# A change to a kernel

A Trainium2 kernel in raw Bass. Each change is traced through the code before it is run; then its result is given, and at the end why.

## The inputs

From the reference program:

~~~python
kernel_name = 'mk_flamingo_gated_d2_seqx_r4_99f862'
~~~

The reference program's inputs, by name, type and shape:

~~~text
x: float32 [4, 512, 512]
ctx_2048: float32 [4, 512, 512]
g_xattn: float32 [2]
g_ffn: float32 [2]
L0_ffn_w_gate: float32 [512, 8]
L0_ffn_wi_0: float32 [8, 512, 256]
L0_ffn_wi_1: float32 [8, 512, 256]
L0_ffn_wo: float32 [8, 256, 512]
L1_xattn_decay: float32 []
L1_xattn_W_in: float32 [512, 512]
L1_xattn_b_in: float32 [512]
L1_xattn_W_out: float32 [512, 512]
L1_xattn_b_out: float32 [512]
L1_xattn_gamma: float32 [512]
L1_xattn_beta: float32 [512]
L1_ffn_Wr: float32 [512, 64]
L1_ffn_router_bias: float32 [64]
L1_ffn_Wg: float32 [64, 512, 128]
L1_ffn_Wu: float32 [64, 512, 128]
L1_ffn_Wd: float32 [64, 128, 512]
L1_ffn_Sg: float32 [2, 512, 512]
L1_ffn_Su: float32 [2, 512, 512]
L1_ffn_Sd: float32 [2, 512, 512]
~~~

## The kernel

This version passes the check below. Parts that the changes do not touch are left out, as marked.

~~~python
from contextlib import ExitStack
import concourse.bass as bass
from concourse import mybir
F32 = mybir.dt.float32
F32R = mybir.dt.float32r
BF16 = mybir.dt.bfloat16
I32 = mybir.dt.int32
U32 = mybir.dt.uint32
ALU = mybir.AluOpType
ACT = mybir.ActivationFunctionType
AX = mybir.AxisListType
P = 128
B, SEQ, D = 4, 512, 512
TILES = B * SEQ // P
TPB = SEQ // P
DB = D // P
HEAD = 64
E0, M0 = 8, 256
# ... lines 19 to 34 left out
def need(eng, sem, value, alone=0):
    if not isinstance(value, int):
        if alone:
            eng.wait_ge(sem, alone)
        eng.wait_ge(sem, value)
    elif value > 0:
        eng.wait_ge(sem, value)
def row(t, k):
    if isinstance(k, int):
        return t[:, k, :]
    return t[:, bass.ds(k, 1), :].rearrange("p o d -> p (o d)")
def valid(*tiles, n=TILES):
    return all(not isinstance(k, int) or 0 <= k < n for k in tiles)
def steps(eng, step, n, ring, lead, tail):
    first, last = max(-(-lead // ring), -(-4 // ring)), (n - lead) // ring
# ... lines 50 to 56 left out
def build(nc, A, out):
    ctx = ExitStack()
    with ctx:
        def sb(name, shape, dt=F32, c=ctx, side=None):
            return c.enter_context(nc.sbuf_tensor(name, shape, dt, side=side))
        bank = [ctx.enter_context(nc.psum_tensor(f"bank{n}", [P, 512], F32)) for n in range(8)]
        x_sb = sb("x_sb", [P, TILES, D])
        ident = sb("ident", [P, P])
        identb = sb("identb", [P, P], BF16)
        onesb = sb("onesb", [P, P], BF16)
        before = sb("before", [P, P], BF16)
# ... lines 68 to 93 left out
        with arena0:
# ... lines 95 to 104 left out
            with held:
                T["zeros"] = sb("zeros", [P, XW], F32, held)
                T["chosen"] = sb("chosen", [P, 2, E0], BF16, held)
# ... lines 108 to 135 left out
def attention(nc, A, T):
    c = ExitStack()
    with c:
        def sb(name, shape, dt=F32):
            return c.enter_context(nc.sbuf_tensor(name, shape, dt))
        def sem(name):
            return c.enter_context(nc.semaphore(name))
        x_sb, bank = T["x_sb"], T["bank"]
        ident, identb, onesb, before = T["ident"], T["identb"], T["onesb"], T["before"]
        gates, iota_e, base0, rowid = T["gates"], T["iota_e"], T["base0"], T["rowid"]
        w01, wo0, s_w0, s_zero1 = T["w01"], T["wo0"], T["s_w0"], T["s_zero1"]
        zeros, chosen = T["zeros"], T["chosen"]
# ... lines 148 to 150 left out
        vT = sb("vT", [P, 2, 4, 3, HEAD])
        negmax = sb("negmax", [P, 2, 8], BF16)
        probs = T["win"][:].rearrange("p (s h) d -> p s h d", s=2)
        attn = sb("attn", [P, D])
        numer = sb("numer", [P, D])
        xnT = sb("xnT", [P, DB, P])
        bn = sb("bn", [P, 2, 6])
# ... lines 158 to 167 left out
        mask = sb("mask", [P, 2, E0], BF16)
# ... lines 169 to 178 left out
        crow = attn[0:1, :]
# ... lines 180 to 193 left out
        k_hi, k_lo, q_parts = (parts.enter_context(nc.sbuf_tensor(n, [P, 2, 2, D], F32R)) for n in ("k_hi", "k_lo", "q_parts"))
        parts.close()
        ctx_late = sb("ctx_late", [P, TILES - 4, D])
        s_xA, s_xB, s_small = sem("xA_loaded"), sem("xB_loaded"), sem("small_loaded")
# ... lines 198 to 202 left out
        q_hi_ready, q_split, recip_ready = sem("q_hi_ready"), sem("q_split"), sem("recip_ready")
# ... lines 204 to 211 left out
        lg_full, mask_ready, pos_full, pos_read = sem("lg_full"), sem("mask_ready"), sem("pos_full"), sem("pos_read")
        slot_ready = sem("slot_ready")
        scattered = T["scattered0"]
        pS, pO, pM, pT = bank[0:2], bank[2:6], bank[6], bank[7]
# ... lines 216 to 224 left out
        def load_k(eng, t, slot):
            at = A["ctx_2048"].rearrange("b (g h c) d -> (b g) h c d", h=2, c=HEAD)
            src = at[t] if isinstance(t, int) else at[bass.ds(t, 1)].rearrange("o h c d -> h (o c) d")
            for h in range(2):
                for half_ in range(2):
                    eng.dma_start(kd[half_ * HEAD:half_ * HEAD + HEAD, slot, h, :], src[h]).then_inc(kd_loaded[slot], 16)
        def load_v(eng, t, slot):
            src = A["ctx_by_column"][t] if isinstance(t, int) else \
# ... lines 233 to 241 left out
        def _(sp):
            sp.dma_start(x_sb[:, 0:NA, :], x_v[:, 0:NA, :]).then_inc(s_xA, 16)
# ... lines 244 to 249 left out
            sp.dma_start(x_sb[:, NA:, :], x_v[:, NA:, :]).then_inc(s_xB, 16)
# ... lines 251 to 259 left out
            def pick(t, u):
                return t[u] if isinstance(u, int) else t[bass.ds(u, 1)].rearrange("o r d -> (o r) d")
            def behind(u):
                at = [w01_v[:, u, :, 0:M0], w01_v[:, u, :, M0:2 * M0], wo0_v[:, u]] if isinstance(u, int) else [
# ... lines 264 to 267 left out
                for n in range(2):
                    chunk = t1[u * 2 + n] if isinstance(u, int) else \
# ... lines 270 to 272 left out
                chunk = sums[u] if isinstance(u, int) else sums[bass.ds(u, 1)].rearrange("o p r d -> p (o r) d")
# ... lines 274 to 300 left out
        def _(pool):
            nc.gpsimd.memset(ident[:], 0.0)
            nc.gpsimd.memset(onesb[:], 1.0)
# ... lines 304 to 307 left out
            nc.gpsimd.memset(chosen[:], 0.0)
# ... lines 309 to 313 left out
            nc.gpsimd.iota(iota_e[:], [[1, E1]], base=0, channel_multiplier=0, allow_small_or_imprecise_dtypes=True)
            nc.gpsimd.iota(base0[:], [[E0_STRIDE, E0]], base=0, channel_multiplier=0,
                           allow_small_or_imprecise_dtypes=True)
            nc.gpsimd.iota(T["base1"][:], [[CAP1, E1]], base=0, channel_multiplier=0,
                           allow_small_or_imprecise_dtypes=True)
            nc.gpsimd.iota(rowid[:], [[0, 1]], base=0, channel_multiplier=1, allow_small_or_imprecise_dtypes=True)
            pool.drain()
            nc.gpsimd.affine_select(ident[:], ident[:], [[-1, P]], ALU.not_equal, 1.0, base=0, channel_multiplier=1)
            nc.gpsimd.affine_select(flip, flip, [[1, P]], ALU.not_equal, 1.0, base=1 - P, channel_multiplier=1)
            nc.gpsimd.affine_select(before[:], onesb[:], [[1, P]], ALU.is_ge, 0.0, base=-1, channel_multiplier=-1)
            pool.drain()
            nc.gpsimd.tensor_copy(identb[:], ident[:])
            pool.drain()
            nc.gpsimd.engine_nop().then_inc(consts_ready, 1)
            def low_half(k, h):
                s = k % 2
                pool.wait_ge(k_hi_ready, k + 1)
                last = nc.gpsimd.tensor_tensor(k_lo[:, s, h, :], kd[:, s, h, :], k_hi[:, s, h, :], ALU.subtract)
                if h:
                    last.then_inc(k_lo_ready, 1)
            for i in range(-3, TILES + 3):
                if valid(i - 3):
                    pool.wait_ge(slot_ready, i - 2)
                    for k in range(2):
                        nc.gpsimd.indirect_dma_start(
                            T["tab0"], bass.IndirectOffsetOnAxis(T["slot0"][:, i - 3, k:k + 1], 0),
                            xn[:, (i - 3) % 2, :], None).then_inc(scattered[(i - 3) % 2], 16)
                if i == TILES + 2:
                    pool.wait_ge(pad_ready, 1)
                    for e in range(6, E0):
                        nc.gpsimd.indirect_dma_start(T["tab0"], bass.IndirectOffsetOnAxis(padrow[:, e:e + 1], 0),
                                                     zeros[:, 0:D], None).then_inc(T["s_padded_too"], 16)
                if valid(i + 2):
                    s = i % 2
                    need(pool, q_split, i + 2)
                    nc.gpsimd.tensor_scalar(q[:], x_sb[:, i + 2, :], ln1[:, s, 0:1], ln1[:, s, 1:2],
                                            ALU.mult, ALU.add).then_inc(q_ready, 1)
                if valid(i + 1):
# ... lines 352 to 359 stand in the diff
                if valid(i + 1):
                    low_half(i + 1, 1)
                cols = [n for n, k in enumerate((i - 1, i + 3)) if valid(k)]
                if cols:
                    a, z = cols[0], cols[-1] + 1
                    pool.wait_ge(var_ready, i + 4)
                    nc.gpsimd.tensor_tensor(rstd[:, a:z], ve[:, a:z], power[:, a:z], ALU.pow)
                    pool.drain()
                    for n, ln in ((0, ln2[:, (i - 1) % 2]), (1, ln1[:, (i + 3) % 2])):
                        if n in cols:
                            if n == 0:
                                need(pool, xn_ready, i - 2)
                            nc.gpsimd.tensor_copy(ln[:, 0:1], rstd[:, n:n + 1])
                            last = nc.gpsimd.tensor_scalar(ln[:, 1:2], mv[:, n, 0:1], rstd[:, n:n + 1], -1.0,
                                                           ALU.mult, ALU.mult)
                            if n == 0:
# ... lines 376 to 381 stand in the diff
            pe.wait_ge(s_small, SMALL)
            pe.wait_ge(crow_ready, 1)
            for j in range(TPB):
                last = nc.tensor.matmul(pM[:, j:j + 1], crow[0:1, j * P:j * P + P], ones[0:1, 0:1], start=True, stop=True)
            last.then_inc(col_full, 1)
            pe.wait_ge(col_ready, 1)
            nc.tensor.matmul(pM[:, 0:TPB], flip, ccol[:, 0, :], start=True, stop=True).then_inc(col_full, 1)
            pe.wait_ge(wsel_ready, 1)
            def weighted_context(tiles):
                for t in tiles:
                    if t in (0, 4):
                        pe.wait_ge(ctx_loaded[t // 4], 16 * (TILES - 4) if t else 64)
                    last = nc.tensor.matmul(pM[0:B, :], wsel[:, t // TPB, t % TPB, :], ctx_at[t],
                                            start=(t == 0), stop=(t == TILES - 1))
                if t == TILES - 1:
                    last.then_inc(ctx_summed, 1)
            def counts():
                nc.tensor.matmul(pS[0][:, 0:E0], onesb[:], mask[:, (TILES - 1) % 2, :], start=True, stop=False)
                nc.tensor.matmul(pS[0][:, 0:E0], onesb[:], chosen[:, (TILES - 1) % 2, :], start=False,
                                 stop=True).then_inc(cnt_full, 1)
            def weights_sum():
                for j in range(TPB):
                    last = nc.tensor.matmul(pS[1][:, 0:1], ccol[:, 1, j:j + 1].broadcast_to([P, P]), ones[:, 0:1],
                                            start=(j == 0), stop=(j == TPB - 1))
                last.then_inc(sum_full, 1)
            def context_columns():
                pe.wait_ge(urow_ready, 1)
                for n in range(DB):
                    last = nc.tensor.transpose(pM[:, n * B:n * B + B], urow[:, n * P:n * P + P], ident[0:B, 0:B])
                last.then_inc(uT_full, 1)
            def scores(i, s, sb_):
                for h in range(2):
                    need(pe, p_ready, i * 8 + (sb_ * 2 + h - 1))
                    for part in (k_hi, k_lo):
                        last = nc.tensor.matmul(pS[h][:], part[:, s, h, sb_ * P:sb_ * P + P], q_parts[:, s, h, :],
                                                start=(part is k_hi), stop=False)
                if sb_ == 3:
                    last.then_inc(qk_done, 1)
                if sb_ == 0:
                    need(pe, pm_read, i * 8 + 8)
                for h in range(2):
                    for t in range(4):
                        m = h * 4 + t
                        last = nc.tensor.matmul(pS[h][:, t * P:t * P + P],
                                                negmax[:, s, m:m + 1].broadcast_to([P, P]), identb[:],
                                                start=False, stop=(t == 3))
                    last.then_inc(s_full, 1)
            def values(k, s, sb_, h):
                need(pe, p_ready, k * 8 + (sb_ * 2 + h + 1))
                nc.tensor.matmul(pO[s * 2 + h][:], vT[:, s, sb_, h:h + 2, :].rearrange("p a c -> p (a c)"),
                                 probs[:, sb_ % 2, h, :], start=(sb_ == 0), stop=(sb_ == 3)).then_inc(p_used, 1)
            def rough(k, s, m):
                h, t = m // 4, m % 4
                need(pe, pm_read, k * 8 + m)
                nc.tensor.matmul(pM[:], q_parts[:, s, h, t * P:t * P + P], k_hi[:, s, h, :],
                                 start=True, stop=True).then_inc(pm_full, 1)
            def step(i, u, odd):
                s, o = odd, 1 - odd
                if valid(i):
                    need(pe, q_split, i + 1)
                    need(pe, k_lo_ready, i + 1)
# ... lines 443 to 458 stand in the diff
                        need(pe, po_read, i - 1)
                        pe.wait_ge(v_loaded[s], u * 32 + 32)
                    for h in range(2):
                        if b == 0 and valid(i - 1):
                            values(i - 1, o, 3, h)
                        if b > 0 and valid(i):
# ... lines 465 to 470 stand in the diff
                            need(pe, k_hi_ready, i + 2)
                        rough(i + 1, o, (0, 2, 4, 7)[b])
                    if isinstance(i, int) and (i, b) == (TILES, 1):
                        weighted_context(range(0, 2))
                    if isinstance(i, int) and (i, b) == (TILES, 3):
                        weighted_context(range(2, 6))
                    if isinstance(i, int) and (i, b) == (TILES + 1, 1):
                        weighted_context(range(9, 10))
                    if isinstance(i, int) and (i, b) == (TILES + 1, 3):
                        weighted_context(range(10, 13))
                    if b == 0 and valid(i - 2):
                        need(pe, pos_read, i - 2)
                        need(pe, xn_ready, i - 1)
                        for t in range(DB):
                            last = nc.tensor.transpose(pT[:, t * P:t * P + P], xn[:, s, t * P:t * P + P], ident[:])
                        last.then_inc(xnT_full, 1)
                    if b == 2 and valid(i - 2):
                        need(pe, xnT_ready, i - 1)
                        for d in range(DB):
                            last = nc.tensor.matmul(pT[:, 0:E0], xnT[:, d, :], wg[:, d, :],
                                                    start=(d == 0), stop=(d == DB - 1))
                        last.then_inc(lg_full, 1)
            steps(pe, step, TILES, 2, 2, 3)
            weighted_context(range(13, TILES))
            context_columns()
        @block.scalar
        def _(act):
            act.wait_ge(s_small, SMALL)
            nc.scalar.activation(decay[0:1, 1:2], decay[0:1, 0:1], ACT.Exp, scale=-1.0)
            nc.scalar.activation(gates[:], graw[:], ACT.Tanh).then_inc(gates_ready, 1)
            def step(i, u, odd):
                s, o = odd, 1 - odd
                for b in range(4):
                    if valid(i):
                        for h in range(2):
                            n = b * 2 + h
                            need(act, p_used, i * 8 + (n - 3))
                            need(act, s_full, i * 8 + (n + 1))
                            nc.scalar.activation(probs[:, b % 2, h, :], pS[h][:], ACT.Exp,
                                                 scale=1.0 / HEAD).then_inc(p_ready, 1)
                    if b == 0 and valid(i - 1):
                        need(act, x1_ready, i - 1)
                        need(act, p_used, i * 8)
                        nc.scalar.copy(attn[0:HEAD, :], pO[o * 2][HEAD:P, :])
                        nc.scalar.copy(attn[HEAD:P, :], pO[o * 2 + 1][0:HEAD, :]).then_inc(sums_ready, 1)
                    if b == 1 and valid(i - 1):
                        for h in range(2):
                            hp = slice(HEAD * h, HEAD * h + HEAD)
                            last = nc.scalar.activation(numer[hp, :], pO[o * 2 + h][hp, :], ACT.Copy, scale=gates[hp, 0:1])
                        last.then_inc(po_read, 1)
                    if b == 0 and valid(i - 2):
                        need(act, xnT_full, i - 1)
                        nc.scalar.copy(xnT[:].rearrange("p d t -> p (d t)"), pT[:]).then_inc(xnT_ready, 1)
                    if b == 3 and valid(i + 2):
                        need(act, qk_done, i + 1)
                        need(act, q_ready, i + 3)
                        for h in range(2):
                            hp = slice(HEAD * h, HEAD * h + HEAD)
                            last = nc.scalar.copy(q_parts[hp, s, h, :], q[hp, :])
                        last.then_inc(q_hi_ready, 1)
# ... lines 531 to 534 left out
                    if b == 3 and valid(i - 1):
# ... lines 536 to 538 left out
                        nc.scalar.activation(xn[:, o, :], row(x_sb, i - 1), ACT.Identity,
# ... lines 540 to 547 left out
        def _(dve):
            dve.wait_ge(consts_ready, 1)
            def state_weights():
# ... lines 551 to 553 left out
                nc.vector.reciprocal(kdec[:], decay[0:1, 2:3])
                dve.drain()
                nc.vector.tensor_tensor_scan(crow, kdec[:].broadcast_to([1, SEQ]), invt[:].broadcast_to([1, SEQ]),
                                             0.0, ALU.mult, ALU.add).then_inc(crow_ready, 1)
# ... lines 558 to 570 left out
                nc.vector.tensor_reduce(negmax[:, s, m:m + 1], pM[:], AX.X, ALU.max,
                                        negate=True).then_inc(pm_read, 1)
            def largest(k):
                need(dve, lg_full, k + 1)
                nc.vector.tensor_copy(logits[:], pT[:, 0:E0])
                dve.drain()
                nc.vector.max(m8[:], logits[:])
            def choose(k, s):
                dve.drain()
                nc.vector.max_index(i8[:], m8[:], logits[:])
                nc.vector.tensor_copy(row(T["top0"], k), m8[:, 0:2])
                dve.drain()
                nc.vector.tensor_copy(idxf[:], i8[:, 0:2])
                dve.drain()
                for c_ in range(2):
                    nc.vector.tensor_scalar(onehot[:, c_, :], iota_e[:, 0:E0], idxf[:, c_:c_ + 1], None, ALU.is_equal)
                dve.drain()
                nc.vector.tensor_tensor(mask[:, s, :], onehot[:, 0, :], onehot[:, 1, :],
                                        ALU.add).then_inc(mask_ready, 1)
            def place(k, s):
                need(dve, pos_full, k + 1)
                nc.vector.tensor_tensor(rows[:], pT[:, 0:E0], base0[:], ALU.add).then_inc(pos_read, 1)
                nc.vector.tensor_tensor(chosen[:, 1 - s, :], chosen[:, s, :], mask[:, s, :], ALU.add)
                dve.drain()
                for c_ in range(2):
                    nc.vector.tensor_tensor_reduce(out=junk[:, c_, :], in0=onehot[:, c_, :], in1=rows[:], scale=1.0,
                                                   scalar=0.0, op0=ALU.mult, op1=ALU.add,
                                                   accum_out=slotf[:, c_:c_ + 1])
                dve.drain()
                nc.vector.tensor_copy(row(T["slot0"], k), slotf[:]).then_inc(slot_ready, 1)
            def step(i, u, odd):
                s, o = odd, 1 - odd
                if isinstance(i, int) and i == NA - 3:
                    dve.wait_ge(s_xB, 16)
                cols = [n for n, k in enumerate((i - 1, i + 3)) if valid(k)]
                for m in range(8):
                    if m == 0 and valid(i - 3):
# ... lines 608 to 628 stand in the diff
                        dve.drain()
                        for n in cols:
                            nc.vector.bn_aggr(mv[:, n, :], bn[:, n, :])
                        dve.drain()
# ... lines 633 to 648 stand in the diff
                dve.drain()
                nc.vector.scalar_tensor_tensor(padf[:], cnt[:], rowid[:, 0:1], base0[:], ALU.add, ALU.add)
                nc.vector.tensor_scalar(nti[:], cnt[:], float(P - 1), None, ALU.add)
                dve.drain()
                nc.vector.tensor_copy(padrow[:], padf[:]).then_inc(pad_ready, 1)
                nc.vector.tensor_scalar(nti[:], nti[:], 7, None, ALU.logical_shift_right)
                dve.drain()
                nc.vector.tensor_copy(ntf[:], nti[:])
                dve.drain()
                nc.vector.tensor_tensor_scan(cum[:], ones[0:1, 0:E0], ntf[0:1, :], 0.0, ALU.mult, ALU.add)
                dve.drain()
                nc.vector.tensor_tensor(past, iota_i.unsqueeze(2).broadcast_to([1, L0_TILES, E0]),
                                        cum[:].unsqueeze(1).broadcast_to([1, L0_TILES, E0]), ALU.is_ge)
                dve.drain()
                nc.vector.tensor_reduce(texp[:], past, AX.X, ALU.add)
                dve.drain()
                nc.vector.tensor_tensor(past, past, ntf[0:1, :].unsqueeze(1).broadcast_to([1, L0_TILES, E0]), ALU.mult)
                dve.drain()
                nc.vector.tensor_reduce(tskip[:], past, AX.X, ALU.add)
                nc.vector.tensor_scalar(trow[:], texp[:], float(E0_STRIDE), None, ALU.mult)
                dve.drain()
                nc.vector.tensor_tensor(tskip[:], iota_i, tskip[:], ALU.subtract)
                dve.drain()
                nc.vector.scalar_tensor_tensor(trow[:], tskip[:], float(P), trow[:], ALU.mult, ALU.add)
                dve.drain()
                nc.vector.tensor_copy(T["tinfo"][0:1, :, 0], trow[:])
                nc.vector.tensor_scalar(T["tinfo"][0:1, :, 1], texp[:], float(E0 - 1), None, ALU.min)
            def rows_of_results():
                ge = big[:, 0:2 * TILES * (E0 - 1)].rearrange("p (t e) -> p t e", e=E0 - 1)
                shape = [P, 2 * TILES, E0 - 1]
                nc.vector.tensor_copy(slots, T["slot0"][:].rearrange("p t k -> p (t k)"))
                nc.vector.tensor_scalar(ntf[:], ntf[:], float(P), float(-E0_STRIDE), ALU.mult, ALU.add)
                dve.drain()
                nc.vector.tensor_tensor(ge, slots.unsqueeze(2).broadcast_to(shape),
                                        base0[:, 1:E0].unsqueeze(1).broadcast_to(shape), ALU.is_ge)
                dve.drain()
                nc.vector.tensor_tensor(ge, ge, ntf[:, 0:E0 - 1].unsqueeze(1).broadcast_to(shape), ALU.mult)
# ... lines 686 to 689 left out
            def summed_bias():
# ... lines 691 to 694 left out
                nc.vector.tensor_scalar(bin_col[:], bin_col[:], csum[:, 0:1], None, ALU.mult)
# ... lines 696 to 699 left out
def mixture0(nc, A, T):
    c = ExitStack()
    with c:
        def sb(name, shape, dt=F32):
            return c.enter_context(nc.sbuf_tensor(name, shape, dt))
        def sem(name):
            return c.enter_context(nc.semaphore(name))
# ... lines 707 to 735 left out
        def _(sp):
            def first_row(i):
                at = tinfo[0:1, i, 0:1] if isinstance(i, int) else \
                    tinfo[0:1, bass.ds(i, 1), 0:1].rearrange("p o d -> p (o d)")
                return sp.value_load(at, min_val=0, max_val=TAB0_ROWS - P)
            def step(i, u, q):
# ... lines 742 to 746 left out
                if isinstance(i, int) and i == 3:
# ... lines 748 to 764 left out
        def _(pool):
# ... lines 766 to 769 left out
            def step(i, u, q):
                e = expert(pool, tinfo, i)
                for m in range(MB):
                    need(pool, dn_hi_ready, i * MB + (m + 1))
                    nc.gpsimd.tensor_tensor(dn_lo[:, m, :], row(wo0, e * MB + m), dn_hi[:, m, :],
                                            ALU.subtract).then_inc(dn_lo_ready, 1)
            steps(pool, step, N, RING, 0, 0)
        @block.tensor
        def _(pe):
            def step(i, u, q):
# ... lines 780 to 815 left out
                if isinstance(i, int) and i == -1:
# ... lines 817 to 826 left out
        def _(act):
# ... lines 828 to 837 left out
            def step(i, u, q):
# ... lines 839 to 850 left out
                if valid(i, n=N):
                    e = expert(act, tinfo, i)
                    for m in range(MB):
                        need(act, y_full if m == MB - 1 else dn_used, i)
                        nc.scalar.copy(dn_hi[:, m, :], row(wo0, e * MB + m)).then_inc(dn_hi_ready, 1)
# ... lines 856 to 861 left out
        def _(dve):
            def split_up(i, e, half):
                at = slice(half * HALF, half * HALF + HALF)
                need(dve, up_hi_ready, 2 * i + (half + 1))
                nc.vector.tensor_tensor(up_lo[:, at, :], blocks(w01, e * DB + half * HALF, HALF), up_hi[:, at, :],
                                        ALU.subtract).then_inc(up_lo_ready, 1)
            def step(i, u, q):
                s, o = q % 2, 1 - q % 2
                if valid(i - 1, n=N):
# ... lines 871 to 875 left out
                    nc.vector.tensor_tensor(in_lo[:, o].rearrange("p m t -> p (m t)"), pI[o][:, 0:M0], hi,
                                            ALU.subtract).then_inc(inT_ready, 1)
                if valid(i + 1, n=N):
                    need(dve, x_hi_ready, i + 2)
                    nc.vector.tensor_tensor(x_lo[:, o].rearrange("p d t -> p (d t)"), pX[o][:],
                                            x_hi[:, o].rearrange("p d t -> p (d t)"), ALU.subtract).then_inc(x_lo_ready, 1)
                if isinstance(i, int) and i == -1:
# ... lines 883 to 888 left out
                if valid(i, n=N):
                    need(dve, g_ready, i + 1)
                    need(dve, inT_full, i - 1)
                    nc.vector.tensor_tensor(inter[:, s, :], act_g[:], pH[s][:, M0:2 * M0],
                                            ALU.mult).then_inc(in_ready, 1)
# ... lines 894 to 901 left out
def expert(eng, tinfo, i):
    at = tinfo[0:1, i, 1:2] if isinstance(i, int) else tinfo[0:1, bass.ds(i, 1), 1:2].rearrange("p o d -> p (o d)")
    return eng.value_load(at, min_val=0, max_val=E0 - 1)
def middle(nc, A, T):
    c = ExitStack()
    with c:
        def sb(name, shape, dt=F32):
            return c.enter_context(nc.sbuf_tensor(name, shape, dt))
        def sem(name):
            return c.enter_context(nc.semaphore(name))
        x_sb, bank, ident, onesb, before = T["x_sb"], T["bank"], T["ident"], T["onesb"], T["before"]
# ... lines 913 to 929 left out
        bn = sb("bn1", [P, TPB, 6])
# ... lines 931 to 940 left out
        mask = sb("mask1", [P, TPB, E1], BF16)
        chosen = T["chosen1"]
# ... lines 943 to 968 left out
        lg_full, mask_ready, pos_full, pos_read = (sem(n) for n in (
# ... lines 970 to 976 left out
        late_hidden = x_sb[:, 0:SharedExperts.CHUNKS, :]
# ... lines 978 to 985 left out
        def halves(g):
            if g == 0:
                return [(h, slice(h * SEQ // 2, (h + 1) * SEQ // 2)) for h in range(2)]
            return [(0, slice(0, SEQ))]
# ... lines 990 to 999 left out
        def split_weights(ops, eng, n):
            w, s = SPLITS[n]
            eng.wait_ge(hi_ready, n + 1)
            return ops.tensor_tensor(w_lo[:, NSH - 1 - s, w, :], stage[w][:, s, :], w_hi[:, s, w, :], ALU.subtract)
# ... lines 1004 to 1018 left out
        def _(pool):
# ... lines 1020 to 1040 left out
            def sum_up(n):
                inverse_std(stat(n - 1, 0))
                for j in range(TPB):
                    pool.wait_ge(y_ready, (n - 1) * TPB + j + 1)
                    nc.gpsimd.tensor_tensor(x_sb[:, n * TPB + j, :], x_sb[:, n * TPB + j, :], beta[:],
                                            ALU.add).then_inc(xb_ready, 1)
                inverse_std(stat(n - 1, 1))
            def keep_low(n):
                for j in range(TPB):
                    pool.wait_ge(fT_ready, TPB * n + j + 1)
                    cols = slice(j * P, j * P + P)
                    nc.gpsimd.tensor_tensor(flat_lo[:, :, cols], flatTt[:, j], flat_hi[:, :, cols],
                                            ALU.subtract).then_inc(fT_kept, 1)
# ... lines 1054 to 1079 left out
        def _(pe):
# ... lines 1081 to 1088 left out
            def mixed(j):
# ... lines 1090 to 1093 left out
                nc.tensor.matmul(x2_bank[j][:], ident[:], x_sb[:, j, :], start=True, stop=False)
# ... lines 1095 to 1112 left out
            def logit(g, j):
                need(pe, fT_ready, g * TPB + (j + 1))
                if j == 0:
                    need(pe, mask_ready, g)
# ... lines 1117 to 1120 left out
            def positions(g):
                need(pe, mask_ready, g + 1)
                need(pe, pos_read, g)
                for j in range(TPB):
                    nc.tensor.matmul(places_of(j), before[:], mask[:, j, :], start=True, stop=False)
                    for i in range(j):
                        nc.tensor.matmul(places_of(j), onesb[:], mask[:, i, :], start=False, stop=False)
                    last = nc.tensor.matmul(places_of(j), onesb[:], chosen[:], start=False, stop=True)
                last.then_inc(pos_full, 1)
# ... lines 1130 to 1145 left out
            def step(g):
                for half, cols in halves(g):
                    for n in range(SharedExperts.CHUNKS):
                        if with_shared(g):
# ... lines 1150 to 1153 left out
                            shared.up(pe, chunk(g, n, half), n, gate, up, cols, fresh=(half == 0 and n < 2), split=split)
# ... lines 1155 to 1185 left out
        def _(act):
# ... lines 1187 to 1204 left out
            def flat_tile(g, j):
                nc.scalar.activation(flat[:, j, 0:D], x_sb[:, g * TPB + j, :], ACT.Identity,
# ... lines 1207 to 1236 left out
            def step(g):
                for half, cols in halves(g):
                    for n in range(SharedExperts.CHUNKS):
                        if with_shared(g):
                            shared.gate(act, chunk(g, n, half), n, gate_up(g, n)[0], cols)
# ... lines 1242 to 1261 left out
        def _(dve):
            nc.vector.tensor_tensor(wtmp[:, 0, :], top0[:, :, 1], top0[:, :, 0], ALU.subtract).then_inc(wexp_ready, 1)
# ... lines 1264 to 1268 left out
            nc.vector.reciprocal(wtmp[:, 0, :], wtmp[:, 2, :])
            dve.drain()
            nc.vector.tensor_scalar(wmix[:, :, 0], wtmp[:, 0, :], gates[:, 2:3], None, ALU.mult)
            dve.drain()
            nc.vector.tensor_tensor(wmix[:, :, 1], wmix[:, :, 0], wtmp[:, 1, :], ALU.mult).then_inc(wexp_ready, 1)
# ... lines 1274 to 1276 left out
            def scale_beta():
                dve.wait_ge(affine_loaded, 32)
                nc.vector.tensor_scalar(beta[:], beta[:], gates[:, 1:2], None, ALU.mult).then_inc(beta_ready, 1)
            def choose(g):
# ... lines 1281 to 1289 left out
                nc.vector.tensor_tensor(wt1[:], m8[:, :, 0:TOP1], m8[:, :, 0:1].broadcast_to([P, TPB, TOP1]),
                                        ALU.subtract).then_inc(less_max, 1)
                dve.drain()
            def mark(g):
# ... lines 1294 to 1301 left out
                nc.vector.tensor_tensor(mask[:], pair[:, :, 0, :], pair[:, :, 1, :], ALU.add).then_inc(mask_ready, 1)
            def find(g):
                need(dve, pos_full, g + 1)
                nc.vector.tensor_tensor(junk[:].rearrange("p (j k) e -> p j k e", j=TPB), onehot[:],
                                        pC[:, 0:TPB * E1].rearrange("p (j e) -> p j e", j=TPB).unsqueeze(2).broadcast_to(
                                            [P, TPB, TOP1, E1]), ALU.mult).then_inc(pos_read, 1)
# ... lines 1308 to 1310 left out
            def place(g):
                nc.vector.tensor_scalar(drop[:], posf[:], float(CAP1), float(E1 * CAP1), ALU.is_ge, ALU.mult)
                nc.vector.scalar_tensor_tensor(by_tile(slotf), idxf[:], float(CAP1), by_tile(posf), ALU.mult, ALU.add)
# ... lines 1314 to 1318 left out
                nc.vector.reciprocal(wsum[:], wsum[:])
                dve.drain()
                nc.vector.tensor_scalar(wsum[:], wsum[:], gates[:, 3:4], None, ALU.mult)
                dve.drain()
                nc.vector.tensor_tensor(flat[:, :, D + 1 + TOP1:D + 1 + 2 * TOP1], wt1[:],
                                        wsum[:].unsqueeze(2).broadcast_to([P, TPB, TOP1]), ALU.mult)
                nc.vector.tensor_tensor(slot1[:], by_tile(slotf), by_tile(drop), ALU.add).then_inc(slot_ready, 1)
                for j in range(TPB):
                    nc.vector.tensor_tensor(chosen[:], chosen[:], mask[:, j, :], ALU.add)
                    dve.drain()
            def scale_and_bias(ln, ready):
                nc.vector.tensor_copy(ln[:, :, 0], rstd[:])
                nc.vector.scalar_tensor_tensor(ln[:, :, 1], mv[:, :, 0], -1.0, rstd[:], ALU.mult,
                                               ALU.mult).then_inc(ready, TPB)
            def measure(tiles=tuple(range(TPB))):
                dve.drain()
                for j in tiles:
                    nc.vector.bn_aggr(mv[:, j, :], bn[:, j, :])
# ... lines 1337 to 1344 left out
            def combine(g, j):
                t = (g + 1) * TPB + j
                dve.wait_ge(gathered[j], (g + 2) * 32)
                for k in range(2):
                    last = nc.vector.scalar_tensor_tensor(row(x_sb, t), y0[:, j, k, :], row(wmix, t)[:, k:k + 1],
                                                          row(x_sb, t), ALU.mult, ALU.add)
                    dve.drain()
                last.then_inc(x2_ready, 1)
            def spread(g, j):
                nc.vector.bn_stats(bn[:, j, :], row(x_sb, (g + 1) * TPB + j))
            def attend(g):
                rooted(stat(g, 1))
                nc.vector.tensor_scalar(rstd[:], rstd[:], gates[:, 1:2], None, ALU.mult)
                for j in range(TPB):
                    nc.vector.scalar_tensor_tensor(z[:, j, :], z[:, j, :], mv[:, j, 0:1], gamma[:],
                                                   ALU.subtract, ALU.mult)
            def attended(g):
                dve.drain()
                for j in range(TPB):
                    t = (g + 1) * TPB + j
                    dve.wait_ge(xb_ready, t - TPB + 1)
                    nc.vector.scalar_tensor_tensor(row(x_sb, t), z[:, j, :], rstd[:, j:j + 1], row(x_sb, t),
                                                   ALU.mult, ALU.add).then_inc(x3_ready, 1)
            def keep(j):
                cols = slice(j * P, j * P + P)
# ... lines 1370 to 1375 left out
                nc.vector.tensor_tensor(flat_lo[:, :, cols], exact, flat_hi[:, :, cols], ALU.subtract).then_inc(fT_kept, 1)
            def mix_in(a):
# ... lines 1378 to 1380 left out
                for j in tiles:
# ... lines 1382 to 1384 left out
                    nc.vector.bn_stats(bn[:, j, :], x2_bank[j][:])
# ... lines 1386 to 1389 left out
                for j in tiles:
                    dve.wait_ge(summary_ready, 1)
                    nc.vector.scalar_tensor_tensor(z[:, j, :], x2_bank[j][:], rstd[:, j:j + 1], summary[:, 0, :],
                                                   ALU.mult, ALU.add).then_inc(y_made, 1)
                dve.drain()
                for j in tiles:
                    nc.vector.bn_stats(bn[:, j, :], z[:, j, :])
            def attend_to(a):
                tiles = (a, a + 1)
                statistics(first_stat(a, 1), tiles)
                nc.vector.tensor_scalar(rstd[:, a:a + 2], rstd[:, a:a + 2], gates[:, 1:2], None, ALU.mult)
                for j in tiles:
                    nc.vector.scalar_tensor_tensor(z[:, j, :], z[:, j, :], mv[:, j, 0:1], gamma[:],
                                                   ALU.subtract, ALU.mult)
            def take_in(a):
                tiles = (a, a + 1)
                dve.drain()
                for j in tiles:
                    dve.wait_ge(x2b_full, j + 1)
                    nc.vector.scalar_tensor_tensor(x_sb[:, j, :], z[:, j, :], rstd[:, j:j + 1], x2_bank[j][:],
                                                   ALU.mult, ALU.add).then_inc(x3_ready, 1)
# ... lines 1411 to 1413 left out
                for j in tiles:
                    nc.vector.bn_stats(bn[:, j, :], x_sb[:, j, :])
# ... lines 1416 to 1420 left out
                nc.vector.scalar_tensor_tensor(lnf[:, a:a + 2, 1], mv[:, a:a + 2, 0], -1.0, rstd[:, a:a + 2],
                                               ALU.mult, ALU.mult).then_inc(lnf_ready, 2)
# ... lines 1423 to 1426 left out
            def made(g):
# ... lines 1428 to 1432 left out
                for j in range(TPB):
                    t = (g + 1) * TPB + j
                    nc.vector.scalar_tensor_tensor(z[:, j, :], row(x_sb, t), rstd[:, j:j + 1], summary[:, g + 1, :],
                                                   ALU.mult, ALU.add).then_inc(y_ready, 1)
            def summed(g):
                dve.drain()
                for j in range(TPB):
                    nc.vector.bn_stats(bn[:, j, :], z[:, j, :])
# ... lines 1441 to 1539 left out
        def _(sp):
# ... lines 1541 to 1553 left out
            def store(g, ready, value):
                tiles = slice(g * TPB, g * TPB + TPB)
                sp.wait_ge(ready, value)
                sp.dma_start(T["out_rows"].rearrange("(t p) d -> p t d", p=P)[:, tiles, :],
                             x_sb[:, tiles, :]).then_inc(T["out_begun"], 16)
# ... lines 1559 to 1588 left out
def load_expert(sp, A, T, n, e):
    slot = expert_slot(T, n)
    for k, name in enumerate(("L1_ffn_Wg", "L1_ffn_Wu", "L1_ffn_Wd")):
        if isinstance(e, int):
# ... lines 1593 to 1596 left out
def experts(nc, A, T):
    c = ExitStack()
    with c:
        def sb(name, shape, dt=F32):
            return c.enter_context(nc.sbuf_tensor(name, shape, dt))
        def sem(name):
            return c.enter_context(nc.semaphore(name))
        bank, ident = T["bank"], T["ident"]
        x_sb, hidden, w_sd = T["x_sb"], T["hidden"], T["w_sd"]
# ... lines 1606 to 1665 left out
        def _(pool):
            pool.wait_ge(T["out_begun"], 16 * B)
            for e in range(E1):
                if e == JOIN:
                    pool.wait_ge(back_read, LATE)
                    pool.wait_ge(added[e % SUMS], entries(e) - 16)
                    nc.gpsimd.dma_start(T["out_rows"].rearrange("(t p) d -> p t d", p=P)[:, FIRST_LATE:FIRST_LATE + LATE, :],
                                        x_sb[:, FIRST_LATE:FIRST_LATE + LATE, :],
# ... lines 1674 to 1742 left out
        def _(dve):
            for i in range(E1 + 1):
                s, o = i % 2, 1 - i % 2
                if i < E1:
                    dve.wait_ge(g_ready, i + 1)
                    need(dve, y_full, i - 1)
                    nc.vector.tensor_tensor(h[:, s, :], g[:, s, :], pH[s][:, CAP1:2 * CAP1], ALU.mult)
# ... lines 1750 to 1752 left out
                    nc.vector.tensor_tensor(h_lo[:, s, :], h[:, s, :], h_hi[:, s, :], ALU.subtract).then_inc(h_ready, 1)
                    dve.wait_ge(down_hi_ready, i + 1)
                    nc.vector.tensor_tensor(down_lo[:, s, :], slots[i % W_RING][:, 2, :], down_hi[:, s, :],
                                            ALU.subtract).then_inc(down_lo_ready, 1)
                    r, m = about[i % X_RING], i % META
                    nc.vector.scalar_tensor_tensor(match[:], r[:, 1:1 + TOP1], T["iota_e"][:, i:i + 1],
                                                   r[:, 1 + TOP1:1 + 2 * TOP1], ALU.is_equal, ALU.mult)
# ... lines 1760 to 1763 left out
                if i >= 1:
# ... lines 1765 to 1768 left out
                    nc.vector.tensor_scalar(y[:, (i - 1) % RING, :], pY[o][:], weight[:, m:m + 1], None,
                                            ALU.mult).then_inc(y_ready, 1)
                if back_at(i - 1) and back_at(i - 1)[1] == CHUNKS - 1:
# ... lines 1772 to 1775 left out
                    nc.vector.tensor_scalar(x_sb[:, FIRST_LATE + j, :], pB[j % 2][:], T["gates"][:, 3:4], None,
                                            ALU.mult).then_inc(back_read, 1)
            dve.wait_ge(rest_loaded, 16)
            nc.vector.tensor_tensor(rest[:], rest[:], x_sb[:, TILES - TPB:, :], ALU.add).then_inc(rest_ready, 1)
class SharedExperts:
    CHUNKS = NSH * HSH // P
    def __init__(self, nc, T, c, tag):
# ... lines 1783 to 1785 left out
        self.up_full, self.g_ready, self.h_ready, self.y_full, self.y_read = (
            c.enter_context(nc.semaphore(f"sh_{s}_{tag}")) for s in ("up_full", "g_ready", "h_ready", "y_full", "y_read"))
    def up(self, pe, c, n, gate, up, cols, fresh, split=None):
        nc, T = self.nc, self.T
        s, at = n // (HSH // P), (n % (HSH // P)) * P
# ... lines 1791 to 1794 left out
        for k, out in ((1, up), (0, gate)):
            for part, (w, x) in enumerate(parts):
                if split and k == 0 and part == 2:
                    need(pe, *split)
                for d in range(DB):
                    wc = slice(d * HSH + at, d * HSH + at + P)
                    last = nc.tensor.matmul(out, w[:, k, wc], x[:, d, cols], start=(d == 0 and part == 0),
                                            stop=(d == DB - 1 and part == 2))
        last.then_inc(self.up_full, 1)
    def gate(self, act, c, n, gate, cols):
        need(act, self.up_full, c + 1)
        need(act, self.h_ready, c - 1)
        self.nc.scalar.activation(self.g[:, n % 2, cols], gate, ACT.Silu).then_inc(self.g_ready, 1)
    def product(self, dve, c, n, up, cols, h):
        need(dve, self.g_ready, c + 1)
        self.nc.vector.tensor_tensor(h[:, n, cols], self.g[:, n % 2, cols], up, ALU.mult).then_inc(self.h_ready, 1)
# ... lines 1811 to 1820 left out
    def add(self, dve, r, j, t, pY):
        x = row(self.T["x_sb"], t)
        need(dve, self.y_full, r * TPB + (j + 1))
        self.nc.vector.scalar_tensor_tensor(x, pY[j][:], self.T["gates"][:, 3:4], x, ALU.mult,
# ... lines 1825 to 1830 left out
def kernel(**inputs):
# ... lines 1832 to 1847 left out
    turned = arrays["in_ctx_2048"].reshape(TILES, 2, HEAD, TPB, P).transpose(0, 4, 1, 3, 2)
# ... lines 1849 to 1854 left out
~~~

## The check

Each version is built for the chip and then run in the instruction-level simulator with its race detector on. The run must end, and the outputs must be finite and agree with the reference within bounds. A version can fail by a data race, a semaphore race, a deadlock, NaN or inf, wrong values, a read of memory that it has not written, or a refusal by the build. The simulator fills memory that was never written with NaN and refuses most reads of bytes that still belong to an earlier tile.

## Change 1, to the kernel above

~~~diff
--- before.py
+++ after.py
@@ -352,8 +352,10 @@
                     low_half(i + 1, 0)
                 if valid(i - 1):
                     pool.wait_ge(po_read, i)
-                    pool.wait_ge(recip_ready, 2 * i)
-                    nc.gpsimd.tensor_tensor(attn[:], attn[:], numer[:], ALU.mult)
+                    for n in range(2):
+                        cols_ = slice(n * D // 2, (n + 1) * D // 2)
+                        pool.wait_ge(recip_ready, 2 * i + n - 1)
+                        nc.gpsimd.tensor_tensor(attn[:, cols_], attn[:, cols_], numer[:, cols_], ALU.mult)
                     pool.drain()
                     nc.gpsimd.tensor_tensor(x_sb[:, i - 1, :], x_sb[:, i - 1, :], attn[:],
                                             ALU.add).then_inc(x1_ready, 1)
@@ -376,6 +378,13 @@
                                 last.then_inc(ln2_ready, 1)
                     pool.drain()
                     nc.gpsimd.engine_nop().then_inc(ln_done, 1)
+                if valid(i + 2):
+                    s = i % 2
+                    pool.wait_ge(q_hi_ready, i + 3)
+                    for h in range(2):
+                        hp, other = (slice(HEAD * n, HEAD * n + HEAD) for n in (h, 1 - h))
+                        last = nc.gpsimd.tensor_tensor(q_parts[other, s, h, :], q[hp, :], q_parts[hp, s, h, :], ALU.subtract)
+                    last.then_inc(q_split, 1)
         @block.tensor
         def _(pe):
             pe.wait_ge(consts_ready, 1)
@@ -443,16 +452,6 @@
                 for b in range(4):
                     if valid(i):
                         scores(i, s, b)
-                    if b == 0 and valid(i - 3):
-                        need(pe, mask_ready, i - 2)
-                        nc.tensor.matmul(pT[:, 0:E0], before[:], mask[:, o, :], start=True, stop=False)
-                        nc.tensor.matmul(pT[:, 0:E0], onesb[:], chosen[:, o, :], start=False,
-                                         stop=True).then_inc(pos_full, 1)
-                        if isinstance(i, int) and i == TILES + 1:
-                            weights_sum()
-                            weighted_context(range(6, 9))
-                        if isinstance(i, int) and i == TILES + 2:
-                            counts()
                     if b > 0 and valid(i + 1):
                         rough(i + 1, o, (None, 1, 3, 5)[b])
                     if b == 1 and valid(i):
@@ -465,6 +464,16 @@
                             values(i, s, b - 1, h)
                         if b == 3 and h == 0 and valid(i + 1):
                             rough(i + 1, o, 6)
+                    if b == 0 and valid(i - 3):
+                        need(pe, mask_ready, i - 2)
+                        nc.tensor.matmul(pT[:, 0:E0], before[:], mask[:, o, :], start=True, stop=False)
+                        nc.tensor.matmul(pT[:, 0:E0], onesb[:], chosen[:, o, :], start=False,
+                                         stop=True).then_inc(pos_full, 1)
+                        if isinstance(i, int) and i == TILES + 1:
+                            weights_sum()
+                            weighted_context(range(6, 9))
+                        if isinstance(i, int) and i == TILES + 2:
+                            counts()
                     if valid(i + 1):
                         if b == 0:
                             need(pe, q_split, i + 2)
@@ -608,21 +617,23 @@
                         place(i - 3, o)
                     if valid(i + 1):
                         rough_max(i + 1, o, m)
-                    if m < 2 and valid(i - 1):
+                    if m < 3 and valid(i - 1):
                         dve.drain()
                         need(dve, sums_ready, i)
-                        cols_ = slice(m * D // 2, (m + 1) * D // 2)
-                        nc.vector.reciprocal(attn[:, cols_], attn[:, cols_]).then_inc(recip_ready, 1)
+                        cols_ = (slice(0, D // 2), slice(D // 2, 3 * D // 4), slice(3 * D // 4, D))[m]
+                        last = nc.vector.reciprocal(attn[:, cols_], attn[:, cols_])
+                        if m != 1:
+                            last.then_inc(recip_ready, 1)
                     if m == 2 and isinstance(i, int) and i == TILES:
                         largest(i - 2)
                         choose(i - 2, s)
-                    if m == 3 and cols:
+                    if m == 3 and valid(i + 3):
+                        if isinstance(i, int):
+                            dve.wait_ge(s_xA, 16)
+                        nc.vector.bn_stats(bn[:, 1, :], row(x_sb, i + 3))
+                    if m == 4 and cols:
                         a, z = cols[0], cols[-1] + 1
                         need(dve, ln_done, i + 3)
-                        if valid(i + 3):
-                            if isinstance(i, int):
-                                dve.wait_ge(s_xA, 16)
-                            nc.vector.bn_stats(bn[:, 1, :], row(x_sb, i + 3))
                         if valid(i - 1):
                             need(dve, x1_ready, i, alone=1)
                             nc.vector.bn_stats(bn[:, 0, :], row(x_sb, i - 1))
@@ -633,16 +644,10 @@
                         nc.vector.tensor_scalar(ve[:, a:z], mv[:, a:z, 1], LN_EPS, None, ALU.add).then_inc(var_ready, 1)
                     if m == 5 and valid(i - 2) and not (isinstance(i, int) and i == TILES):
                         largest(i - 2)
-                    if m == 6 and valid(i - 2) and not (isinstance(i, int) and i == TILES):
+                    if m == 7 and valid(i - 2) and not (isinstance(i, int) and i == TILES):
                         choose(i - 2, s)
                 if isinstance(i, int) and i == -3:
                     state_weights()
-                if valid(i + 2):
-                    need(dve, q_hi_ready, i + 3)
-                    for h in range(2):
-                        hp, other = (slice(HEAD * n, HEAD * n + HEAD) for n in (h, 1 - h))
-                        last = nc.vector.tensor_tensor(q_parts[other, s, h, :], q[hp, :], q_parts[hp, s, h, :], ALU.subtract)
-                    last.then_inc(q_split, 1)
             def tiles_of_experts():
                 dve.wait_ge(cnt_full, 1)
                 nc.vector.tensor_copy(cnt[:], pS[0][:, 0:E0])
~~~

### Trace

1. Hunks in order.
- Pool, line 352: the `attn * numer` product is cut into column halves, each with its own `recip_ready` wait.
- Pool, line 376: the q split moves here. It reads `q` and `q_parts[hp]`, writes `q_parts[other]`, waits on `q_hi_ready` and increments `q_split`.
- PE, lines 443 and 465: the positions matmuls (bank 7, `pT`), `weights_sum`, `weighted_context(6,9)` and `counts` move below `values` in pass b.
- DVE, line 608: the reciprocal becomes three pieces, m = 0, 1, 2, with increments at m = 0 and 2. `bn_stats(bn[:, 1])` runs at m = 3, ahead of `ln_done`. The rest of the statistics move to m = 4.
- DVE, line 633: `choose` moves from m = 6 to m = 7, and the q split leaves DVE.

2. Does `recip_ready` count match? Two increments per step with `valid(i - 1)`, i = 1..16. At i = 1, Pool waits 1 and then 2; at i = 8, 15 and 16; at i = 16, 31 and 32. DVE's total after step i is 2i, and 2i−1 arrives with the m = 0 piece. That piece is columns 0:256, exactly Pool's first half. Pieces 256:384 and 384:512 make the second half.

3. The m = 1 reciprocal carries no increment. Does the m = 2 increment cover it? Each m < 3 block begins with `dve.drain()`, so piece 1 has finished before piece 2 starts. While Pool multiplies 0:256, DVE may still write 256:512: disjoint bytes. The next overwrite of `attn` by ACT sits behind `need(act, x1_ready, i - 1)`, after both halves and Pool's drain. `numer` is covered by `po_read, i` before, and by that same `x1_ready` wait for reuse.

4. Pool q split, operands. For h = 0, inputs are `q[0:64]` and `q_parts[0:64, s, 0]`, output `q_parts[64:128, s, 0]`. All are SBUF, 64 partitions, starts 0 and 64. Both inputs start together. F32R output from a Pool subtract has the form of `k_lo` from `kd` and `k_hi`. The open point is the output on other partitions than the inputs: the GPSIMD page of the Trainium skill describes each core working on its own 16 partitions, but states no prohibition of different start partitions for input and output. This remains a residual doubt, not a finding.

5. Does Pool→Pool ordering matter here? The skill's GPSIMD page warns that consecutive Pool instructions are no barrier between cores. The split reads `q` written by Pool earlier in the step, but ACT waited `q_ready, i + 3`, and Pool waits `q_hi_ready, i + 3` after that. h = 1 reads `q_parts[64:128, s, 1]`, while h = 0 wrote `[64:128, s, 0]`: different columns. The next write of `q` waits `q_split >= i + 2`. At i = −1 that is 1, given at the end of i = −2; at i = 13 it is 15, given at the end of 12. Only h = 1 increments, yet each core takes its instructions in FIFO order, so h = 0 is finished too.

6. WAR on `q_parts[:, s]`: tile i's operands are read by PE's `scores(i, ...)`. ACT waits `qk_done, i + 1` before writing the upper parts and incrementing `q_hi_ready`. Pool's wait inherits that. PE's `need(pe, q_split, i + 2)` before `rough(i + 1)` now receives Pool's count: after Pool step i−1 it is i+2. Exact.

7. Does the new Pool wait make a cycle? At middle step i = 5, Pool waits `q_hi_ready` 8. ACT gives it at b = 3, after `qk_done` 6 and `q_ready` 8 (Pool, same step, earlier). `qk_done` 6 needs PE `scores(5, 3)`, which follows `rough(6, 4)` needing `pm_read` 52, DVE's m = 3 reduction of step 5. DVE's m = 3 has passed place, the reciprocals and nothing of Pool step 5. The m = 4 reduction also precedes the block with `x1_ready`. So PE reaches `scores(5, 3)` without the end of Pool's step 5. ACT's `xn` write, which needs `ln2`, follows the q copy, and Pool makes `ln2` before its new wait. Lines 531–534 are left out but stand after `q_hi_ready`.

8. Can DVE m = 4 stall Pool? Pool waits `var_ready, i + 4`. DVE m = 4 needs `ln_done, i + 3` (end of Pool's statistics block in step i−1) and `x1_ready, i`. That needs `recip_ready` 2i from m = 2 and `po_read` from ACT b = 1. All are earlier. At i = −3, `ln_done` 0 and no tile i−1: no stall.

9. `bn_stats(bn[:, 1])` before `ln_done`: is anything of Pool's overwritten? Pool reads `mv` and `rstd`, not `bn`; `mv` and `ve` are still written after the wait. The earlier `bn_aggr` read of `bn` is followed by a drain. New statistics meet `dve.drain()` before `bn_aggr`. `x_sb` row i+3 keeps its `s_xA` wait, and `s_xB` is taken at i = NA−3.

10. PE positions. `pT` was last used by the logits of step i−1; `need(pe, mask_ready, i - 2)` follows DVE's logits copy. The transposes in the same b = 0 still come later and wait `pos_read, i - 2`. DVE m = 0 waits `pos_full`; PE must first pass `scores(i, 0)`, needing `pm_read` 8i+8 from DVE step i−1, and `values(i - 1, o, 3, h)`, needing `p_ready` up to 8i from ACT step i−1. Neither needs DVE step i. At b = 0 the rough matmul follows positions, as before.
At i = 17, `values(16, ...)` is invalid, so `weights_sum` and `weighted_context(6,9)` still fall between ranges 2:6 and 9:10. At i = 18, `counts` follows positions of tile 15.

11. `choose` at m = 7: `largest` at m = 5 leaves `logits` and `m8` untouched by m = 6, and `choose` begins with a drain. `mask_ready` for tile i−2 is awaited only in PE step i+1. `place` at the next m = 0 waits `pos_full`, which follows `mask_ready`, so `onehot` is complete. At i = 16 the special pair at m = 2 runs after the third reciprocal; its logits need PE b = 2, where `xnT_ready` 15 comes from ACT b = 0. At i = 17, m = 7 handles tile 15.

12. Removed DVE wait: did `q_hi_ready` order other DVE work? `negmax` reuse is ordered by `pm_full`, since matmuls complete in program order behind the older scores. `attn` has `sums_ready`; `pS` has `cnt_full`. Lines 558–570 are partly left out, but nothing printed leans on it.

13. Weighing: counts agree at first, middle and last trips, and no cycle appears. The riskiest new access is Pool's write of `q_parts[other, s, h, :]`, closed in time by `pool.wait_ge(q_hi_ready, i + 3)` over ACT's `qk_done` wait; the partition shift on Pool is the remaining doubt, which would be a refusal. The forecast is a pass.

Verdict before the run: it passes the check (chance of passing: 84 in 100).

### Result

The version failed with a data race.

~~~text
RaceCondition: Serialization hazard (Pool instruction with Q7 core 0 reading SBUF partitions 64-79 then Pool instruction with Q7 core 4 reading SBUF partitions 64-79): the earlier instruction is Pool instruction #82 and engine Pool is only synchronized with Pool instructions through #79 when the current instruction issues; two Q7 cores both reading, or both writing, the same 16 SBUF partitions at the same time can corrupt data and hang the Pool engine (seen on trn2 hardware). Make the Pool engine wait for the earlier instruction's completion before it issues the current one.
Earlier instruction:
I-379 :  PL TensorTensor out=[dt.float32r@q_parts_set+512:[[2048, 64], [1, 512]]] in=[dt.float32@q_set+32768:[[512, 64], [1, 512]], dt.float32r@q_parts_set+131584:[[2048, 64], [1, 512]]] op=AluOpType.subtract  update:S[q_split]++1
Current instruction:
I-383 :  PL DMACopy out=[dt.float32@tab0_set:[[512, 18432], [1, 512]]] in=[dt.float32@xn_set:[[1024, 128], [1, 512]], dt.int32@slot0_set:[[32, 128], [1, 1]], R[Pool_last_index_381]] queue=qPoolDynamic mode=Copy oob_is_err=True cce_op=AluOpType.bypass single_packet=False ant_dge_precooked=False  update:S[scattered_even]+=16
~~~

## Trying a fix

The earlier instruction, #82, is the h = 1 subtraction of the moved q split: its inputs start at partition 64 (32768 / 512), and Pool counts its cores from there, so core 0 reads partitions 64-79. The current instruction is the first `slot0` scatter at i = 3, whose core 4 reads those same partitions. The split at the end of i = 2 is followed directly by that scatter. `slot_ready` comes from DVE and says nothing of #82; `need(pool, q_split, i + 2)` stands only after the scatters. The added `last.then_inc(q_split, 1)` thus leaves Pool synchronized through #79 only. A repair can make Pool await #82 before any later Pool instruction. A wait behind the split also covers i = 14, where no q wait remains. No other printed Pool compute instruction starts at partition 64.

~~~diff
--- before.py
+++ after.py
@@ -386,4 +386,5 @@
                         last = nc.gpsimd.tensor_tensor(q_parts[other, s, h, :], q[hp, :], q_parts[hp, s, h, :], ALU.subtract)
                     last.then_inc(q_split, 1)
+                    pool.wait_ge(q_split, i + 3)
         @block.tensor
         def _(pe):
~~~

The first split, at i = -2, brings `q_split` to 1, and the last, at i = 13, to 16, so `i + 3` is exact. Pool waits only for its own issued instruction, which cannot close a cycle. The later q wait already separated splits from full-width writes in steps -1 to 2 without complaint. Before the split, the statistics block ends in `pool.drain()`. The remaining risk is a hazard after i = 3 that the stopped run never reached. Chance of passing: 82 in 100.

The patched version passed the check.

The run shows that the wait closes the reported hazard and that the check finds no other fault; the check is a simulation, not a run on a chip. "No other printed Pool compute instruction starts at partition 64" is false of outputs: the `h = 0` half writes `q_parts` from there, and the wait covers it too. The patch cures the fault, giving up overlap between the split's end and the next scatters. `need(pool, q_split, i + 2)` is now redundant.

## Why change 1 failed

The rule is the message's: two Q7 cores may not read, or write, the same 16 SBUF partitions at once. In a Pool compute instruction the cores are counted from the operand's start partition. A chip would be at risk too: the hazard is real on trn2, as corruption or a Pool hang, though neither need occur on every run. Before the change the split ran on `nc.vector`, with no Q7 core involved.

The trace in hindsight. Step 5 failed by what it left out. Its sentence "The next write of `q` waits `q_split >= i + 2`" is true, but the step asks only about bytes of `q` and `q_parts`. It did not ask which Pool instruction comes next, so the `if valid(i - 3):` block at the loop top escaped it. It also looked only for data dependences, so two reads by different cores went unasked.

Step 4 saw the shifted partitions but treated them as a question of legality. Deriving the cores from the start partition and comparing the next full-height instruction would have shown the overlap. Step 13 carried the doubt forward as a build refusal, which was the wrong failure.

The `recip_ready`, `q_split` and `pm_read` counts recount correctly, and step 7's order holds.

To carry over. For any two Pool instructions, DMA issues included, that both read or both write the same 16 SBUF partitions, find the core that each uses there; a compute instruction counts its cores from the operand's start partition. Where the cores differ, check that Pool awaits the earlier instruction's completion before it issues the later one, even if the tensors differ.
